# A change to a kernel

A Trainium2 kernel in raw Bass. Each change is traced through the code before it is run; then its result is given, and at the end why.

## The inputs

From the reference program:

~~~python
kernel_name = 'mk_adj_resnorm_d1_adj_r2_044b35'
_drawn_inputs = setup_inputs
def setup_inputs(seed: int=0):
    np.random.seed(seed)
    _w = jnp.asarray
    def _rec_inputs():
        import jax
        import jax.numpy as jnp
        _gk = jax.random.key(seed)
        x = -0.0005207 + 1.001 * jax.random.normal(jax.random.fold_in(_gk, 1), (4096, 128), jnp.float32)
        _a = jax.random.bernoulli(jax.random.fold_in(_gk, 2), 0.00390625, (4096, 4096))
        adj = _a.astype(jnp.int32)
        return (x, adj)
    x, adj = _rec_inputs()
    def _L0_gnn_setup():
        import jax, jax.numpy as jnp
        import numpy as np
        N = 4096
        IN_F = 128
        OUT_F = 128
        ALPHA = 0.2
        NEG_INF = -1000000000000.0
        def _xavier(key, shape, gain=1.414):
            fan_in, fan_out = (shape[0], shape[1])
            bound = gain * np.sqrt(6.0 / (fan_in + fan_out))
            return jax.random.uniform(key, shape, jnp.float32, -bound, bound)
        key = jax.random.key(seed)
        k1, k2, k3, k4 = jax.random.split(key, 4)
        inp = jax.random.normal(k1, (N, IN_F), jnp.float32)
        adj = jax.random.randint(k2, (N, N), 0, 2, jnp.int32)
        W = _xavier(k3, (IN_F, OUT_F))
        a = _xavier(k4, (2 * OUT_F, 1))
        return {'inp': inp, 'adj': adj, 'W': W, 'a': a}
    _L0_gnn_all = _L0_gnn_setup()
    _L0_gnn_in = {k: v for k, v in _L0_gnn_all.items() if k in ('W', 'a')}
    del _L0_gnn_all
    return {'x': x, 'adj': adj, 'L0_gnn_W': _L0_gnn_in['W'], 'L0_gnn_a': _L0_gnn_in['a']}
def setup_inputs(seed=0):
    import zlib
    import numpy as np
    out = dict(_drawn_inputs(seed))
    spreads = {}
    factors = {}
    for name, (base, spread) in spreads.items():
        noise = np.random.default_rng([zlib.crc32(name.encode()), seed]).standard_normal(out[name].shape)
        drawn = base * np.exp(spread * noise) if base else spread * noise
        out[name] = jnp.asarray(drawn.astype(out[name].dtype))
    for name, factor in factors.items():
        out[name] = (out[name] * factor).astype(out[name].dtype)
    return out
~~~

## The kernel

This version passes the check below. Parts that the changes do not touch are left out, as marked.

~~~python
from contextlib import ExitStack
import numpy as np
import concourse.bass as bass
from concourse import mybir
F32 = mybir.dt.float32
BF16 = mybir.dt.bfloat16
I32 = mybir.dt.int32
ALU = mybir.AluOpType
ACT = mybir.ActivationFunctionType
AX = mybir.AxisListType
P = 128
N = 4096
TILES = 8
ROWS = TILES * P
HALF = ROWS // 2
CHUNKS = N // ROWS
STEPS = N // P
PAIR = 2
UNITS = STEPS // PAIR
ADJ_RING = 4
BODY = ADJ_RING
TURNS = UNITS // BODY
MASK_RING = BODY
P_RING = PAIR * BODY
TAIL = (range(0, 2), range(2, 4), range(4, 6), range(6, 7), range(7, 8))
GROUPS = len(TAIL)
GROUPED = 8
LAST_SLOT = P + 2
TINY = float(np.finfo(np.float32).tiny)
WARMING = 7
TOTALS_AT = 7
EXP_AT = 1
RESIDUAL_AT, MOMENTS_AT, RESULT_AT = 3, 4, 6
CUT_AT, TURN_AT, TURNED_AT = 1, 2, 7
YW = P + 1
HW = P + 2
YS = 132
BANK = 512
SLOT = 256
ALPHA = 0.2
LIFT = 60.0
CUT = float(np.exp(np.float64(LIFT + 1.0)))
OPEN = 1.0e27
EPS = 1e-5
FIRST = 2 * P
PIECES = ((0, FIRST), (FIRST, ROWS), (ROWS, 2 * ROWS), (2 * ROWS, 3 * ROWS), (3 * ROWS, 4 * ROWS))
R_PIECES = (slice(0, FIRST), slice(ROWS - FIRST, ROWS), slice(FIRST, ROWS - FIRST))
Y_GROUP = 4
def gat_layer(nc, x_rows, x_cols, packed, adj, out, r_dram):
    with ExitStack() as ctx:
        def sb(name, shape, dt=F32):
            return ctx.enter_context(nc.sbuf_tensor(name, shape, dt))
        def sem(name):
            return ctx.enter_context(nc.semaphore(name))
        xT = sb("xT", [P, N])
# ... lines 56 to 82 left out
        p_ring = sb("p_ring", [P, P_RING, ROWS])
# ... lines 84 to 86 left out
        scale = sb("scale", [P, TILES])
# ... lines 88 to 91 left out
        resid = sb("resid", [P, ROWS])
        stats = sb("stats", [P, TILES, 6])
        moments = sb("moments", [P, TILES, 2])
        eps_col = sb("eps_col", [P, 1])
        var_eps = sb("var_eps", [P, TILES])
        power = sb("power", [P, TILES])
        rstd = sb("rstd", [P, TILES])
        res = sb("res", [P, 2, ROWS])
        floored = sb("floored", [P, TILES])
        open_h = sb("open_h", [P, ROWS])
        mean_exp = sb("mean_exp", [P, P])
        mean_part = sb("mean_part", [P, P])
        lonely = sb("lonely", [P, P])
        ps = ctx.enter_context(nc.psum_tensor("ps", [P, 8 * BANK], F32))
        def acc(chunk):
            half = (chunk % 2) * 4 * BANK
            return ps[:, half:half + 4 * BANK].rearrange("p (n c) -> p n c", c=SLOT)
        def sums(c, tiles):
            if c == CHUNKS - 1 and tiles[0] in (0, TILES - 1):
                bank = ps[:, 4 * BANK:4 * BANK + 3 * LAST_SLOT].rearrange("p (n c) -> p n c", c=LAST_SLOT)
                return bank[:, 0:2] if tiles[0] == 0 else bank[:, 2:3]
            return acc(c)[:, tiles[0]:tiles[-1] + 1]
        def sums_of(c, n):
            if c == CHUNKS - 1 and n in (0, 1):
                return sums(c, TAIL[0])[:, n]
            return sums(c, range(n, n + 1))[:, 0]
        y3 = y[:, :].rearrange("p (t c) -> p t c", c=YS)
        f = y3[:, :, P]
        wa_ps = ps[:, BANK:BANK + 2]
        max_ps = ps[:, BANK:BANK + P]
        s1_ps = (ps[:, 3 * BANK:3 * BANK + FIRST], ps[:, 2 * BANK:2 * BANK + FIRST], ps[:, BANK:2 * BANK])
        r_turned_ps = ps[0:STEPS, 4 * BANK:4 * BANK + P]
        hsum_ps = ps[:, 5 * BANK:5 * BANK + P]
        warm_ps = ps[:, 0:BANK]
        w_landed = sem("w_landed")
# ... lines 127 to 130 left out
        stored = [sem("stored0"), sem("stored1")]
# ... lines 132 to 164 left out
        mask_ready = sem("mask_ready")
        p_ready = sem("p_ready")
        piece_ready = sem("piece_ready")
        p_used = sem("p_used")
# ... lines 169 to 177 left out
        stats_ready = sem("stats_ready")
        moments_ready = sem("moments_ready")
        var_ready = sem("var_ready")
        rstd_ready = sem("rstd_ready")
        res_ready = sem("res_ready")
        last_res_ready = sem("last_res_ready")
        mean_exp_ready = sem("mean_exp_ready")
        mean_part_ready = sem("mean_part_ready")
        mean_low_ready = sem("mean_low_ready")
        lonely_ready = sem("lonely_ready")
        floor_ready = sem("floor_ready")
        last_scale_ready = sem("last_scale_ready")
        last_empty_found = sem("last_empty_found")
        last_open_ready = sem("last_open_ready")
        last_exp_ready = sem("last_exp_ready")
        last_x_ready = sem("last_x_ready")
        last_part_ready = sem("last_part_ready")
        last_resid_ready = sem("last_resid_ready")
        last_stats_ready = sem("last_stats_ready")
        last_moments_ready = sem("last_moments_ready")
        last_var_ready = sem("last_var_ready")
        last_rstd_ready = sem("last_rstd_ready")
        block = ctx.enter_context(nc.Block())
        @block.sync
        def _(sp):
            for i, (lo, hi) in enumerate(PIECES):
                sp.dma_start(xT[:, lo:hi], x_cols[:, lo:hi]).then_inc(xT_landed[i], 16)
            for k in range(PAIR):
                sp.dma_start(adj_ring[:, 0, k], adj[0][:, k]).then_inc(first_adj[k], 16)
            for s in range(1, ADJ_RING):
                sp.dma_start(adj_ring[:, s], adj[s]).then_inc(adj_landed[s], 16)
            with sp.Fori(1, CHUNKS * TURNS) as turn:
                for s in range(BODY):
                    sp.wait_ge(mask_ready, turn * BODY + (s - ADJ_RING + 1))
                    sp.dma_start(adj_ring[:, s], adj[bass.ds(turn * BODY + s, 1)].rearrange("u p k i -> p (u k) i")
                                 ).then_inc(adj_landed[s], 16)
            for g in range(GROUPS):
                cols = slice(TAIL[g][0] * P, (TAIL[g][-1] + 1) * P)
                sp.wait_ge(last_res_ready, g + 1)
                sp.dma_start(out[CHUNKS - 1][:, cols], res[:, (CHUNKS - 1) % 2, cols]).then_inc(last_stored, 16)
            sp.wait_ge(last_stored, 16 * GROUPS)
        @block.gpsimd
        def _(pool):
            pool.wait_ge(xsum_done, CHUNKS)
            nc.gpsimd.tensor_tensor(x_pair[:], x_part[:, 0:2], x_part[:, 2:4], ALU.add).then_inc(xsum_added, 1)
            pool.wait_ge(xsum_added, 1)
            nc.gpsimd.tensor_tensor(x_sum[:], x_pair[:, 0:1], x_pair[:, 1:2], ALU.add).then_inc(xsum_added, 1)
            pool.wait_ge(xsum_added, 2)
            pool.wait_ge(consts_set, 1)
            nc.gpsimd.tensor_scalar(x_sum_wide[:], ones_sq[:], x_sum[:], None, ALU.mult).then_inc(xsum_spread, 1)
            def make_y(tiles):
                nc.gpsimd.tensor_tensor(y3[:, tiles, 0:P], y3[:, tiles, 0:P],
                                        f[:, tiles].unsqueeze(2).broadcast_to([P, tiles.stop - tiles.start, P]), ALU.mult
                                        ).then_inc(y_ready, 1)
            pool.wait_ge(qf_ready, 2)
            pool.wait_ge(h_copied[0], 1)
            make_y(slice(0, 2))
            make_y(slice(2, Y_GROUP))
            pool.wait_ge(r_rows_ready, 1)
            pool.dma_start(r_dram, r_turned_sb[:]).then_inc(r_stored, 16)
            pool.wait_ge(r_stored, 16)
            r_line = r_dram.rearrange("t p -> (t p)").unsqueeze(0)
            pool.dma_start(r[:, ROWS:N], r_line[:, ROWS:N].broadcast_to([P, N - ROWS])).then_inc(r_landed, 16)
            for c in range(2):
                pool.dma_start(x_sb[:, c], x_rows[c]).then_inc(x_landed[c], 16)
            def rows_of(tensor, tiles):
                return tensor[:, tiles[0] * P:(tiles[-1] + 1) * P]
            def new_h(g, before, tiles):
                t = slice(tiles[0], tiles[-1] + 1)
                pool.wait_ge(scale_ready, g + 1)
                pool.wait_ge(num_ready, g + 1)
                if before:
                    pool.wait_ge(resid_ready, before)
                nc.gpsimd.tensor_tensor(rows_of(h_new, tiles).rearrange("p (n c) -> p n c", c=P),
                                        rows_of(num, tiles).rearrange("p (n c) -> p n c", c=P),
                                        scale[:, t].unsqueeze(2).broadcast_to([P, len(tiles), P]), ALU.mult
                                        ).then_inc(h_new_ready, 1)
            def inverse_deviation(g, before, tiles):
                t = slice(tiles[0], tiles[-1] + 1)
                pool.wait_ge(moments_ready, g + 1)
                nc.gpsimd.tensor_scalar(var_eps[:, t], moments[:, t, 1], EPS, None, ALU.add).then_inc(var_ready, 1)
                pool.wait_ge(var_ready, g + 1)
                if before:
                    pool.wait_ge(res_ready, before)
                nc.gpsimd.tensor_tensor(rstd[:, t], var_eps[:, t], power[:, t], ALU.pow).then_inc(rstd_ready, 1)
            for c in range(CHUNKS - 1):
                new_h(c, c, range(TILES))
                pool.wait_ge(part_ready, c + 1)
                if c + 2 < CHUNKS:
                    pool.dma_start(x_sb[:, c % 2], x_rows[c + 2]).then_inc(x_landed[c % 2], 16)
                inverse_deviation(c, c, range(TILES))
                pool.wait_ge(res_ready, c + 1)
                pool.dma_start(out[c], res[:, c % 2]).then_inc(stored[c % 2], 16)
            for g in range(GROUPS):
                t = slice(TAIL[g][0], TAIL[g][-1] + 1)
                pool.wait_ge(last_var_ready, g + 1)
                if g == 0:
                    pool.wait_ge(res_ready, CHUNKS - 1)
                nc.gpsimd.tensor_tensor(rstd[:, t], var_eps[:, t], power[:, t], ALU.pow).then_inc(last_rstd_ready, 1)
            pool.wait_ge(stored[0], 32)
            pool.wait_ge(stored[1], 16)
        @block.scalar
        def _(act):
            act.dma_start(weights[:], packed).then_inc(w_landed, 16)
            act.wait_ge(consts_set, 1)
            nc.scalar.activation(table_junk[:], eps_col[:], ACT.Exp)
            def sum_of_x(c):
                if c == 0:
                    act.wait_ge(xT_landed[0], 16)
                act.wait_ge(xT_landed[c + 1], 16)
                if c >= 1:
                    act.wait_ge(xsum_done, c)
                nc.scalar.activation(x_copy[:], xT[:, c * ROWS:(c + 1) * ROWS], ACT.Identity, accum_out=x_part[:, c:c + 1]
                                     ).then_inc(xsum_done, 1)
            def copy_h(c):
                act.wait_ge(h_summed, c + 1)
                act.wait_ge(scores_copied, c + 1)
                nc.scalar.copy(y3[:, c * TILES:(c + 1) * TILES, 0:P], acc(c)[:, :, 0:P]).then_inc(h_copied[1], 1)
            sum_of_x(0)
            sum_of_x(1)
# ... lines 298 to 301 left out
            def first_rows(piece):
                act.wait_ge(s1_summed, piece + 1)
                nc.scalar.activation(r[:, R_PIECES[piece]], s1_ps[piece], ACT.Exp, bias=q_bias[:], scale=-(1.0 - ALPHA)
                                     ).then_inc(r_raw, 1)
            act.wait_ge(bias_ready, 1)
            first_rows(0)
            act.wait_ge(scores_copied, CHUNKS)
            nc.scalar.activation(q[:], s2, ACT.Exp, bias=q_bias[:], scale=1.0 - ALPHA).then_inc(qf_ready, 1)
            act.wait_ge(bias_ready, 2)
            nc.scalar.activation(f, s2, ACT.Exp, bias=f_bias[:], scale=ALPHA).then_inc(qf_ready, 1)
            first_rows(1)
            first_rows(2)
            def mask(s, landed):
                act.wait_ge(adj_landed[s], landed)
                nc.scalar.activation(mask_ring[:, s], adj_ring[:, s], ACT.Relu, scale=OPEN).then_inc(mask_ready, 1)
            def scale_y(t, column):
                return nc.scalar.activation(y3[:, t, 0:P], y3[:, t, 0:P], ACT.Copy, scale=column)
            def first_y(group):
                act.wait_ge(qf_ready, 2)
                act.wait_ge(h_copied[0], group // 4 + 1)
                act.wait_ge(h_copied[1], 2)
                for t in range(group * Y_GROUP, (group + 1) * Y_GROUP):
                    u = scale_y(t, y3[:, t, P:P + 1])
                u.then_inc(y_scaled, 1)
            def exp_of_h(g, before, tiles):
                cols = slice(tiles[0] * P, (tiles[-1] + 1) * P)
                act.wait_ge(h_new_ready, g + 1)
                if before:
                    act.wait_ge(part_ready, before)
                nc.scalar.activation(exp_h[:, cols], h_new[:, cols], ACT.Exp).then_inc(exp_ready, 1)
            for k in range(PAIR):
                act.wait_ge(adj_landed[1], 16)
                if k == 1:
                    act.wait_ge(first_mask, PAIR)
                m = nc.scalar.activation(mask_ring[:, 1, k], adj_ring[:, 1, k], ACT.Relu, scale=OPEN)
                if k == 0:
                    m.then_inc(second_mask, 1)
                else:
                    m.then_inc(mask_ready, 2)
            first_y(1)
            mask(2, 16)
            first_y(2)
            mask(3, 16)
            first_y(3)
            act.wait_ge(scores_copied, CHUNKS)
            nc.scalar.activation(r_cols[:], s1, ACT.Exp, bias=q_bias[:], scale=-(1.0 - ALPHA)).then_inc(r_cols_raw, 1)
            def adj_count(turn, s):
                return turn * 16 if s == 0 else turn * 16 + 16
            def turn_of_masks(turn, exp_of=None, y_groups=()):
                for s in range(BODY):
                    act.wait_ge(p_ready, turn * (PAIR * BODY) + PAIR * (s - MASK_RING + 1))
                    mask(s, adj_count(turn, s))
                    if exp_of is not None and s == EXP_AT:
                        exp_of_h(exp_of, exp_of, range(TILES))
                    if s in y_groups:
                        first_y(y_groups[s])
# ... lines 358 to 360 left out
            for c in range(1, CHUNKS):
                turn_of_masks(c * TURNS)
                turn_of_masks(c * TURNS + 1, c - 1)
                with act.Fori(c * TURNS + 2, (c + 1) * TURNS) as turn:
                    turn_of_masks(turn)
            act.wait_ge(hsum_copied, 1)
            nc.scalar.activation(mean_exp[:], h_sum[:], ACT.Exp, scale=1.0 / N).then_inc(mean_exp_ready, 1)
            c = CHUNKS - 1
            for g in range(GROUPS):
                cols = slice(TAIL[g][0] * P, (TAIL[g][-1] + 1) * P)
                act.wait_ge(floor_ready, g + 1)
                nc.scalar.activation(open_h[:, cols].rearrange("p (n c) -> p n c", c=P), sums(c, TAIL[g])[:, :, 0:P], ACT.Relu
                                     ).then_inc(last_open_ready, 1)
                act.wait_ge(last_scale_ready, g + 1)
                act.wait_ge(part_ready, CHUNKS - 1)
                for n in TAIL[g]:
                    e = nc.scalar.activation(exp_h[:, n * P:(n + 1) * P], sums_of(c, n)[:, 0:P], ACT.Exp, scale=scale[:, n:n + 1])
                e.then_inc(last_exp_ready, 1)
        @block.vector
        def _(dve):
            nc.vector.memset(warm[:], 0.0).then_inc(warm_set, 1)
            nc.vector.memset(power[:], -0.5)
            nc.vector.memset(ones_sq[:], 1.0)
            nc.vector.memset(eps_col[:], EPS).then_inc(consts_set, 1)
            dve.wait_ge(wa_summed, 1)
            nc.vector.tensor_copy(w_ext[:, P:HW], wa_ps).then_inc(wa_set, 1)
            dve.wait_ge(wa_set, 1)
            dve.wait_ge(consts_set, 1)
            nc.vector.tensor_scalar(wa1_wide[:], ones_sq[:], w_ext[:, P + 1:HW], None, ALU.mult).then_inc(wa1_spread, 1)
            def copy_scores(c):
                dve.wait_ge(h_summed, c + 1)
                nc.vector.tensor_copy(scores[:, c * TILES:(c + 1) * TILES, :], acc(c)[:, :, P:HW]).then_inc(scores_copied, 1)
            def copy_h(c):
                nc.vector.tensor_copy(y3[:, c * TILES:(c + 1) * TILES, 0:P], acc(c)[:, :, 0:P]).then_inc(h_copied[0], 1)
            copy_scores(0)
            copy_h(0)
# ... lines 397 to 399 left out
            dve.wait_ge(scores_copied, CHUNKS - 1)
            nc.vector.reduce_max(part_max[:, 0:1], s2[:, 0:STEPS - TILES], AX.X).then_inc(part_max_done, 1)
            dve.wait_ge(part_max_done, 1)
            nc.vector.tensor_scalar(peak[:], ident, part_max[:, 0:1], None, ALU.mult).then_inc(peak_set, 1)
            dve.wait_ge(h_summed, CHUNKS)
            nc.vector.reduce_max(part_max[:, 1:2], acc(CHUNKS - 1)[:, :, P], AX.X).then_inc(part_max_done, 1)
            dve.wait_ge(peak_set, 1)
            dve.wait_ge(part_max_done, 2)
# ... lines 408 to 412 left out
            dve.wait_ge(top_found, 1)
            nc.vector.tensor_scalar(q_bias[:], top[:], -(1.0 - ALPHA), LIFT, ALU.mult, ALU.add).then_inc(bias_ready, 1)
            nc.vector.tensor_scalar(f_bias[:], top[:], -ALPHA, None, ALU.mult).then_inc(bias_ready, 1)
            def first_mask_of(k):
                dve.wait_ge(first_adj[k], 16)
                nc.vector.tensor_scalar(mask_ring[:, 0, k], adj_ring[:, 0, k], OPEN, 0.0, ALU.mult, ALU.max).then_inc(first_mask, 1)
            def weigh(rows, k, q_col):
                m = mask_ring[:, (k // PAIR) % MASK_RING, k % PAIR]
                nc.vector.scalar_tensor_tensor(p_ring[:, k % P_RING], rows, q_col, m, ALU.max, ALU.min).then_inc(p_ready, 1)
            first_mask_of(0)
            for piece, cols in enumerate(R_PIECES):
                dve.wait_ge(r_raw, piece + 1)
                nc.vector.tensor_scalar(r[:, cols], r[:, cols], CUT, None, ALU.min).then_inc(r_ready, 1)
                if piece == 0:
                    dve.wait_ge(qf_ready, 1)
# ... lines 428 to 430 left out
                nc.vector.scalar_tensor_tensor(p_ring[:, 0, cols], r[:, cols], q[:, 0:1], mask_ring[:, 0, 0, cols],
                                               ALU.max, ALU.min).then_inc(p_ready if last else piece_ready, 1)
            first_mask_of(1)
            def totals(c, g, before, tiles):
                a = acc(c)
                t = slice(tiles[0], tiles[-1] + 1)
                nc.vector.tensor_scalar(empty[:, t], a[:, t, P], 0.0, None, ALU.is_equal).then_inc(empty_found, 1)
                dve.wait_ge(empty_found, g + 1)
                nc.vector.scalar_tensor_tensor(total[:, t], empty[:, t], float(N), a[:, t, P], ALU.mult, ALU.add
# ... lines 440 to 443 left out
                for n in tiles:
                    if n == tiles[1]:
                        dve.wait_ge(total_done, g + 1)
                        nc.vector.reciprocal(scale[:, t], total[:, t]).then_inc(scale_ready, 1)
                    u = nc.vector.scalar_tensor_tensor(num[:, n * P:(n + 1) * P], h_sum[:], empty[:, n:n + 1], a[:, n, 0:P],
                                                       ALU.mult, ALU.add)
                u.then_inc(num_ready, 1)
            def residual(g, c, tiles):
                cols = slice(tiles[0] * P, (tiles[-1] + 1) * P)
                dve.wait_ge(exp_ready, g + 1)
                dve.wait_ge(x_landed[c % 2], 16 * (c // 2 + 1))
                nc.vector.scalar_tensor_tensor(part_sum[:, cols], exp_h[:, cols], 1.0, x_sb[:, c % 2, cols], ALU.min, ALU.add
                                               ).then_inc(part_ready, 1)
                dve.wait_ge(part_ready, g + 1)
                nc.vector.scalar_tensor_tensor(resid[:, cols], h_new[:, cols], 0.0, part_sum[:, cols], ALU.max, ALU.add
                                               ).then_inc(resid_ready, 1)
            def row_moments(g, tiles):
                dve.wait_ge(resid_ready, g + 1)
                for n in tiles:
                    u = nc.vector.bn_stats(stats[:, n], resid[:, n * P:(n + 1) * P])
                u.then_inc(stats_ready, 1)
                dve.wait_ge(stats_ready, g + 1)
                for n in tiles:
                    u = nc.vector.bn_aggr(moments[:, n], stats[:, n])
                u.then_inc(moments_ready, 1)
            def normalise(c, tiles):
                for n in tiles:
                    cols = slice(n * P, (n + 1) * P)
                    u = nc.vector.tensor_scalar(res[:, c % 2, cols], resid[:, cols], moments[:, n, 0:1], rstd[:, n:n + 1],
                                                ALU.subtract, ALU.mult)
                return u
            for c in range(CHUNKS):
# ... lines 476 to 478 left out
                for k in range(PAIR * BODY):
# ... lines 480 to 486 left out
                    elif step == PAIR + 1:
                        dve.wait_ge(mask_ready, 2)
                    elif step % PAIR == 0:
                        dve.wait_ge(mask_ready, step // PAIR + 1)
                    if step >= P_RING:
                        dve.wait_ge(p_used, step - P_RING + 1)
                    weigh(rows, k, q[:, k:k + 1])
                    if c >= 1 and k == TOTALS_AT:
                        dve.wait_ge(p_used, c * STEPS)
                        totals(c - 1, c - 1, c - 1, range(TILES))
                def turn_of_steps(turn, between):
                    for k in range(PAIR * BODY):
                        if k % PAIR == 0:
                            dve.wait_ge(mask_ready, turn * BODY + (c * UNITS + k // PAIR + 1))
                        dve.wait_ge(p_used, turn * (PAIR * BODY) + (c * STEPS + k - P_RING + 1))
                        weigh(rows, k, q[:, bass.ds(turn * (PAIR * BODY) + k, 1)])
                        if between:
                            between(k)
                def last_stages(k):
                    if k == RESIDUAL_AT:
                        residual(c - 1, c - 1, range(TILES))
                    if k == MOMENTS_AT:
                        row_moments(c - 1, range(TILES))
                    if k == RESULT_AT:
                        dve.wait_ge(rstd_ready, c)
                        if c - 1 >= 2:
                            dve.wait_ge(stored[(c - 1) % 2], 16 * ((c - 1) // 2))
                        normalise(c - 1, range(TILES)).then_inc(res_ready, 1)
                def turn_rows(k):
                    if k == CUT_AT:
                        dve.wait_ge(r_cols_raw, 1)
                        nc.vector.tensor_scalar(r_cols[:], r_cols[:], CUT, None, ALU.min).then_inc(r_cols_cut, 1)
                    if k == TURNED_AT:
                        dve.wait_ge(r_turned, 1)
                        nc.vector.tensor_copy(r_turned_sb[:], r_turned_ps).then_inc(r_rows_ready, 1)
                turn_of_steps(1, last_stages if c >= 1 else turn_rows)
                with dve.Fori(2, TURNS) as turn:
                    turn_of_steps(turn, None)
                if c == 0:
                    dve.wait_ge(hsum_summed, 1)
                    nc.vector.tensor_copy(h_sum[:], hsum_ps).then_inc(hsum_copied, 1)
            c = CHUNKS - 1
            dve.wait_ge(mean_exp_ready, 1)
            nc.vector.tensor_scalar(mean_part[:], h_sum[:], 1.0 / N, 0.0, ALU.mult, ALU.max).then_inc(mean_part_ready, 1)
            nc.vector.tensor_scalar(mean_exp[:], mean_exp[:], 1.0, 1.0, ALU.min, ALU.subtract).then_inc(mean_low_ready, 1)
            dve.wait_ge(mean_part_ready, 1)
            dve.wait_ge(mean_low_ready, 1)
            nc.vector.tensor_tensor(lonely[:], mean_part[:], mean_exp[:], ALU.add).then_inc(lonely_ready, 1)
            dve.wait_ge(lonely_ready, 1)
            dve.wait_ge(x_landed[c % 2], 16 * (c // 2 + 1))
            def last_totals(g):
                t = slice(TAIL[g][0], TAIL[g][-1] + 1)
                dve.wait_ge(last_sums, g + 1)
                if g == 0:
                    dve.wait_ge(h_new_ready, c)
                nc.vector.tensor_scalar(floored[:, t], sums(c, TAIL[g])[:, :, P], TINY, None, ALU.max).then_inc(floor_ready, 1)
                dve.wait_ge(floor_ready, g + 1)
                nc.vector.reciprocal(scale[:, t], floored[:, t]).then_inc(last_scale_ready, 1)
                nc.vector.tensor_scalar(empty[:, t], floored[:, t], TINY, None, ALU.is_equal).then_inc(last_empty_found, 1)
            def last_rows(g):
                dve.wait_ge(last_empty_found, g + 1)
                for n in TAIL[g]:
                    cols = slice(n * P, (n + 1) * P)
                    u = nc.vector.scalar_tensor_tensor(num[:, cols], lonely[:], empty[:, n:n + 1], x_sb[:, c % 2, cols],
                                                       ALU.mult, ALU.add)
                u.then_inc(last_x_ready, 1)
                cols = slice(TAIL[g][0] * P, (TAIL[g][-1] + 1) * P)
                dve.wait_ge(last_exp_ready, g + 1)
                dve.wait_ge(last_x_ready, g + 1)
                nc.vector.scalar_tensor_tensor(part_sum[:, cols], exp_h[:, cols], 1.0, num[:, cols], ALU.min, ALU.add
                                               ).then_inc(last_part_ready, 1)
                dve.wait_ge(last_part_ready, g + 1)
                dve.wait_ge(last_open_ready, g + 1)
                for n in TAIL[g]:
                    cols = slice(n * P, (n + 1) * P)
                    u = nc.vector.scalar_tensor_tensor(resid[:, cols], open_h[:, cols], scale[:, n:n + 1], part_sum[:, cols],
                                                       ALU.mult, ALU.add)
                u.then_inc(last_resid_ready, 1)
            def last_moments(g):
                t = slice(TAIL[g][0], TAIL[g][-1] + 1)
                dve.wait_ge(last_resid_ready, g + 1)
                for n in TAIL[g]:
                    u = nc.vector.bn_stats(stats[:, n], resid[:, n * P:(n + 1) * P])
                u.then_inc(last_stats_ready, 1)
                dve.wait_ge(last_stats_ready, g + 1)
                for n in TAIL[g]:
                    u = nc.vector.bn_aggr(moments[:, n], stats[:, n])
                u.then_inc(last_moments_ready, 1)
                dve.wait_ge(last_moments_ready, g + 1)
                nc.vector.tensor_scalar(var_eps[:, t], moments[:, t, 1], EPS, None, ALU.add).then_inc(last_var_ready, 1)
            for g in range(GROUPS + 1):
                if g < GROUPS:
                    last_totals(g)
                    last_rows(g)
                    last_moments(g)
                if g >= 1:
                    dve.wait_ge(last_rstd_ready, g)
                    if g == 1:
                        dve.wait_ge(stored[c % 2], 16)
                    normalise(c, TAIL[g - 1]).then_inc(last_res_ready, 1)
        @block.tensor
        def _(pe):
            pe.wait_ge(warm_set, 1)
            for _ in range(WARMING):
                nc.tensor.matmul(warm_ps, warm[:, 0:P], warm[:], start=True, stop=True)
            pe.wait_ge(w_landed, 16)
            nc.tensor.matmul(wa_ps, wT, a_sb, start=True, stop=True).then_inc(wa_summed, 1)
            for _ in range(2):
                nc.tensor.matmul(warm_ps, warm[:, 0:P], warm[:], start=True, stop=True)
# ... lines 596 to 613 left out
            def sum_rows(piece):
                lo, hi = R_PIECES[piece].start, R_PIECES[piece].stop
                for at in range(lo, hi, FIRST):
                    m = nc.tensor.matmul(s1_ps[piece][:, at - lo:at - lo + FIRST], wa1_wide[:], xT[:, at:at + FIRST],
                                         start=True, stop=True)
                m.then_inc(s1_summed, 1)
            sum_rows(0)
            pe.wait_ge(consts_set, 1)
            pe.wait_ge(peak_set, 2)
            nc.tensor.matmul(max_ps, ones_sq[:], peak[:], start=True, stop=True).then_inc(max_spread, 1)
            sum_rows(1)
            pe.wait_ge(top_found, 1)
            sum_rows(2)
            def add_up(c, k, tiles, y_tile, first):
                for n in tiles:
                    m = nc.tensor.matmul(sums_of(c, n)[:, 0:YW], p_ring[:, k % P_RING, n * P:(n + 1) * P], y_tile,
                                         start=(first and n % 2 == 0), stop=True, skip_group_check=True)
                return m
            for c in range(CHUNKS):
                if c == 1:
                    pe.wait_ge(hsum_copied, 1)
                if c >= 2:
                    pe.wait_ge(num_ready, c - 1)
                for k in range(PAIR * BODY):
                    tiles = range(TILES)
                    if c == 0 and k == 0:
# ... lines 640 to 647 left out
                    if c == 0 and k == Y_GROUP:
                        pe.wait_ge(y_scaled, 1)
                    pe.wait_ge(p_ready, c * STEPS + k + 1)
                    add_up(c, k, tiles, y3[:, k, 0:YW], k == 0).then_inc(p_used, 1)
                if c == 0:
                    for k in range(PAIR * BODY, 2 * PAIR * BODY):
                        if k % Y_GROUP == 0:
                            pe.wait_ge(y_scaled, k // Y_GROUP)
                        pe.wait_ge(p_ready, k + 1)
                        add_up(c, k, range(TILES), y3[:, k, 0:YW], False).then_inc(p_used, 1)
                        if k == PAIR * BODY + TURN_AT:
                            pe.wait_ge(r_cols_cut, 1)
                            pe.wait_ge(h_copied[1], 2)
                            pe.wait_ge(scores_copied, CHUNKS)
                            nc.tensor.transpose(r_turned_ps, r_cols[:], ident).then_inc(r_turned, 1)
                            pe.wait_ge(xsum_spread, 1)
                            nc.tensor.matmul(hsum_ps, x_sum_wide[:], w_ext[:, 0:P], start=True, stop=True
                                             ).then_inc(hsum_summed, 1)
                turns = TURNS - 1 if c == CHUNKS - 1 else TURNS
                with pe.Fori(2 if c == 0 else 1, turns) as turn:
                    for k in range(PAIR * BODY):
                        if c == 0 and k % Y_GROUP == 0:
                            pe.wait_ge(y_scaled, turn * (PAIR * BODY // Y_GROUP) + k // Y_GROUP)
                        pe.wait_ge(p_ready, turn * (PAIR * BODY) + (c * STEPS + k + 1))
                        add_up(c, k, range(TILES), y[:, bass.ds(turn * (PAIR * BODY * YS) + k * YS, YW)], False
                               ).then_inc(p_used, 1)
            c = CHUNKS - 1
            for k in range(STEPS - PAIR * BODY, STEPS - GROUPED):
                pe.wait_ge(p_ready, c * STEPS + k + 1)
                add_up(c, k, range(TILES), y3[:, k, 0:YW], False).then_inc(p_used, 1)
            for g in range(GROUPS):
                if TAIL[g][0] == TILES - 1:
                    pe.wait_ge(last_exp_ready, 1)
                for k in range(STEPS - GROUPED, STEPS):
                    if g == 0:
                        pe.wait_ge(p_ready, c * STEPS + k + 1)
                    m = add_up(c, k, TAIL[g], y3[:, k, 0:YW], False)
                m.then_inc(last_sums, 1)
def kernel(x, adj, L0_gnn_W, L0_gnn_a):
# ... lines 687 to 698 left out
    aps = [nc.dram_tensor(n, list(v.shape), mybir.dt.from_np(v.dtype), kind="ExternalInput").ap() for n, v in arrays.items()]
    out = nc.dram_tensor("out", [CHUNKS, P, ROWS], F32, kind="ExternalOutput").ap()
    r_dram = nc.dram_tensor("r_dram", [STEPS, P], F32, kind="Internal").ap()
# ... lines 702 to 705 left out
~~~

## The check

Each version is built for the chip and then run in the instruction-level simulator with its race detector on. The run must end, and the outputs must be finite and agree with the reference within bounds. A version can fail by a data race, a semaphore race, a deadlock, NaN or inf, wrong values, a read of memory that it has not written, or a refusal by the build. The simulator fills memory that was never written with NaN and refuses most reads of bytes that still belong to an earlier tile.

## Change 1, to the kernel above

~~~diff
--- before.py
+++ after.py
@@ -22,10 +22,12 @@
 TURNS = UNITS // BODY
 MASK_RING = BODY
 P_RING = PAIR * BODY
-TAIL = (range(0, 2), range(2, 4), range(4, 6), range(6, 7), range(7, 8))
+TAIL = (range(0, 3), range(3, 4), range(4, 5), range(5, 6), range(6, 7), range(7, 8))
 GROUPS = len(TAIL)
-GROUPED = 8
+LATE = 4
+GROUPED = P_RING + LATE
 LAST_SLOT = P + 2
+LAST_HOME = ((4, 0), (4, 1), (4, 2), (5, 0), (6, 0), (5, 1), (6, 1), (7, 0))
 TINY = float(np.finfo(np.float32).tiny)
 WARMING = 7
 TOTALS_AT = 7
@@ -102,19 +104,23 @@
         mean_exp = sb("mean_exp", [P, P])
         mean_part = sb("mean_part", [P, P])
         lonely = sb("lonely", [P, P])
+        minus_mean = sb("minus_mean", [P, TILES])
+        shift = sb("shift", [P, TILES])
         ps = ctx.enter_context(nc.psum_tensor("ps", [P, 8 * BANK], F32))
         def acc(chunk):
             half = (chunk % 2) * 4 * BANK
             return ps[:, half:half + 4 * BANK].rearrange("p (n c) -> p n c", c=SLOT)
-        def sums(c, tiles):
-            if c == CHUNKS - 1 and tiles[0] in (0, TILES - 1):
-                bank = ps[:, 4 * BANK:4 * BANK + 3 * LAST_SLOT].rearrange("p (n c) -> p n c", c=LAST_SLOT)
-                return bank[:, 0:2] if tiles[0] == 0 else bank[:, 2:3]
-            return acc(c)[:, tiles[0]:tiles[-1] + 1]
+        def last_sums_of(tiles):
+            bank, slot = LAST_HOME[tiles[0]]
+            at = bank * BANK + slot * LAST_SLOT
+            return ps[:, at:at + len(tiles) * LAST_SLOT].rearrange("p (n c) -> p n c", c=LAST_SLOT)
         def sums_of(c, n):
-            if c == CHUNKS - 1 and n in (0, 1):
-                return sums(c, TAIL[0])[:, n]
-            return sums(c, range(n, n + 1))[:, 0]
+            return last_sums_of(range(n, n + 1))[:, 0] if c == CHUNKS - 1 else acc(c)[:, n]
+        def p_of(c, k):
+            if c == CHUNKS - 1 and k >= STEPS - LATE:
+                at = (k - (STEPS - LATE)) * ROWS
+                return xT[:, at:at + ROWS]
+            return p_ring[:, k % P_RING]
         y3 = y[:, :].rearrange("p (t c) -> p t c", c=YS)
         f = y3[:, :, P]
         wa_ps = ps[:, BANK:BANK + 2]
@@ -181,6 +187,7 @@
         rstd_ready = sem("rstd_ready")
         res_ready = sem("res_ready")
         last_res_ready = sem("last_res_ready")
+        final_res_ready = sem("final_res_ready")
         mean_exp_ready = sem("mean_exp_ready")
         mean_part_ready = sem("mean_part_ready")
         mean_low_ready = sem("mean_low_ready")
@@ -196,7 +203,10 @@
         last_stats_ready = sem("last_stats_ready")
         last_moments_ready = sem("last_moments_ready")
         last_var_ready = sem("last_var_ready")
+        final_var_ready = sem("final_var_ready")
+        minus_mean_ready = sem("minus_mean_ready")
         last_rstd_ready = sem("last_rstd_ready")
+        shift_ready = sem("shift_ready")
         block = ctx.enter_context(nc.Block())
         @block.sync
         def _(sp):
@@ -213,7 +223,10 @@
                                  ).then_inc(adj_landed[s], 16)
             for g in range(GROUPS):
                 cols = slice(TAIL[g][0] * P, (TAIL[g][-1] + 1) * P)
-                sp.wait_ge(last_res_ready, g + 1)
+                if g < GROUPS - 1:
+                    sp.wait_ge(last_res_ready, g + 1)
+                else:
+                    sp.wait_ge(final_res_ready, 1)
                 sp.dma_start(out[CHUNKS - 1][:, cols], res[:, (CHUNKS - 1) % 2, cols]).then_inc(last_stored, 16)
             sp.wait_ge(last_stored, 16 * GROUPS)
         @block.gpsimd
@@ -268,12 +281,21 @@
                 inverse_deviation(c, c, range(TILES))
                 pool.wait_ge(res_ready, c + 1)
                 pool.dma_start(out[c], res[:, c % 2]).then_inc(stored[c % 2], 16)
+            pool.wait_ge(res_ready, CHUNKS - 1)
             for g in range(GROUPS):
                 t = slice(TAIL[g][0], TAIL[g][-1] + 1)
-                pool.wait_ge(last_var_ready, g + 1)
-                if g == 0:
-                    pool.wait_ge(res_ready, CHUNKS - 1)
+                if g < GROUPS - 1:
+                    pool.wait_ge(last_moments_ready, g + 1)
+                    nc.gpsimd.tensor_scalar(var_eps[:, t], moments[:, t, 1], EPS, None, ALU.add).then_inc(last_var_ready, 1)
+                    nc.gpsimd.tensor_scalar(minus_mean[:, t], moments[:, t, 0], -1.0, None, ALU.mult).then_inc(minus_mean_ready, 1)
+                    pool.wait_ge(last_var_ready, g + 1)
+                else:
+                    pool.wait_ge(final_var_ready, 1)
                 nc.gpsimd.tensor_tensor(rstd[:, t], var_eps[:, t], power[:, t], ALU.pow).then_inc(last_rstd_ready, 1)
+                if g < GROUPS - 1:
+                    pool.wait_ge(minus_mean_ready, g + 1)
+                    pool.wait_ge(last_rstd_ready, g + 1)
+                    nc.gpsimd.tensor_tensor(shift[:, t], minus_mean[:, t], rstd[:, t], ALU.mult).then_inc(shift_ready, 1)
             pool.wait_ge(stored[0], 32)
             pool.wait_ge(stored[1], 16)
         @block.scalar
@@ -369,13 +391,22 @@
             for g in range(GROUPS):
                 cols = slice(TAIL[g][0] * P, (TAIL[g][-1] + 1) * P)
                 act.wait_ge(floor_ready, g + 1)
-                nc.scalar.activation(open_h[:, cols].rearrange("p (n c) -> p n c", c=P), sums(c, TAIL[g])[:, :, 0:P], ACT.Relu
+                nc.scalar.activation(open_h[:, cols].rearrange("p (n c) -> p n c", c=P), last_sums_of(TAIL[g])[:, :, 0:P], ACT.Relu
                                      ).then_inc(last_open_ready, 1)
                 act.wait_ge(last_scale_ready, g + 1)
                 act.wait_ge(part_ready, CHUNKS - 1)
                 for n in TAIL[g]:
                     e = nc.scalar.activation(exp_h[:, n * P:(n + 1) * P], sums_of(c, n)[:, 0:P], ACT.Exp, scale=scale[:, n:n + 1])
                 e.then_inc(last_exp_ready, 1)
+                if g >= 1:
+                    act.wait_ge(shift_ready, g)
+                    if g == 1:
+                        act.wait_ge(stored[c % 2], 16)
+                    for n in TAIL[g - 1]:
+                        cols = slice(n * P, (n + 1) * P)
+                        u = nc.scalar.activation(res[:, c % 2, cols], resid[:, cols], ACT.Identity, bias=shift[:, n:n + 1],
+                                                 scale=rstd[:, n:n + 1])
+                    u.then_inc(last_res_ready, 1)
         @block.vector
         def _(dve):
             nc.vector.memset(warm[:], 0.0).then_inc(warm_set, 1)
@@ -416,9 +447,11 @@
             def first_mask_of(k):
                 dve.wait_ge(first_adj[k], 16)
                 nc.vector.tensor_scalar(mask_ring[:, 0, k], adj_ring[:, 0, k], OPEN, 0.0, ALU.mult, ALU.max).then_inc(first_mask, 1)
-            def weigh(rows, k, q_col):
+            def weigh(rows, k, q_col, p_tile=None):
                 m = mask_ring[:, (k // PAIR) % MASK_RING, k % PAIR]
-                nc.vector.scalar_tensor_tensor(p_ring[:, k % P_RING], rows, q_col, m, ALU.max, ALU.min).then_inc(p_ready, 1)
+                if p_tile is None:
+                    p_tile = p_ring[:, k % P_RING]
+                nc.vector.scalar_tensor_tensor(p_tile, rows, q_col, m, ALU.max, ALU.min).then_inc(p_ready, 1)
             first_mask_of(0)
             for piece, cols in enumerate(R_PIECES):
                 dve.wait_ge(r_raw, piece + 1)
@@ -520,12 +553,18 @@
                         dve.wait_ge(r_turned, 1)
                         nc.vector.tensor_copy(r_turned_sb[:], r_turned_ps).then_inc(r_rows_ready, 1)
                 turn_of_steps(1, last_stages if c >= 1 else turn_rows)
-                with dve.Fori(2, TURNS) as turn:
+                with dve.Fori(2, TURNS - 1 if c == CHUNKS - 1 else TURNS) as turn:
                     turn_of_steps(turn, None)
                 if c == 0:
                     dve.wait_ge(hsum_summed, 1)
                     nc.vector.tensor_copy(h_sum[:], hsum_ps).then_inc(hsum_copied, 1)
             c = CHUNKS - 1
+            for k in range(STEPS - PAIR * BODY, STEPS):
+                if k % PAIR == 0:
+                    dve.wait_ge(mask_ready, c * UNITS + k // PAIR + 1)
+                if k < STEPS - LATE:
+                    dve.wait_ge(p_used, c * STEPS + k - P_RING + 1)
+                weigh(r[:, c * ROWS:(c + 1) * ROWS], k, q[:, k:k + 1], p_of(c, k))
             dve.wait_ge(mean_exp_ready, 1)
             nc.vector.tensor_scalar(mean_part[:], h_sum[:], 1.0 / N, 0.0, ALU.mult, ALU.max).then_inc(mean_part_ready, 1)
             nc.vector.tensor_scalar(mean_exp[:], mean_exp[:], 1.0, 1.0, ALU.min, ALU.subtract).then_inc(mean_low_ready, 1)
@@ -539,7 +578,7 @@
                 dve.wait_ge(last_sums, g + 1)
                 if g == 0:
                     dve.wait_ge(h_new_ready, c)
-                nc.vector.tensor_scalar(floored[:, t], sums(c, TAIL[g])[:, :, P], TINY, None, ALU.max).then_inc(floor_ready, 1)
+                nc.vector.tensor_scalar(floored[:, t], last_sums_of(TAIL[g])[:, :, P], TINY, None, ALU.max).then_inc(floor_ready, 1)
                 dve.wait_ge(floor_ready, g + 1)
                 nc.vector.reciprocal(scale[:, t], floored[:, t]).then_inc(last_scale_ready, 1)
                 nc.vector.tensor_scalar(empty[:, t], floored[:, t], TINY, None, ALU.is_equal).then_inc(last_empty_found, 1)
@@ -563,7 +602,6 @@
                                                        ALU.mult, ALU.add)
                 u.then_inc(last_resid_ready, 1)
             def last_moments(g):
-                t = slice(TAIL[g][0], TAIL[g][-1] + 1)
                 dve.wait_ge(last_resid_ready, g + 1)
                 for n in TAIL[g]:
                     u = nc.vector.bn_stats(stats[:, n], resid[:, n * P:(n + 1) * P])
@@ -572,18 +610,16 @@
                 for n in TAIL[g]:
                     u = nc.vector.bn_aggr(moments[:, n], stats[:, n])
                 u.then_inc(last_moments_ready, 1)
-                dve.wait_ge(last_moments_ready, g + 1)
-                nc.vector.tensor_scalar(var_eps[:, t], moments[:, t, 1], EPS, None, ALU.add).then_inc(last_var_ready, 1)
-            for g in range(GROUPS + 1):
-                if g < GROUPS:
-                    last_totals(g)
-                    last_rows(g)
-                    last_moments(g)
-                if g >= 1:
-                    dve.wait_ge(last_rstd_ready, g)
-                    if g == 1:
-                        dve.wait_ge(stored[c % 2], 16)
-                    normalise(c, TAIL[g - 1]).then_inc(last_res_ready, 1)
+            for g in range(GROUPS):
+                last_totals(g)
+                last_rows(g)
+                last_moments(g)
+            n = TILES - 1
+            dve.wait_ge(last_moments_ready, GROUPS)
+            nc.vector.tensor_scalar(var_eps[:, n:], moments[:, n:, 1], EPS, None, ALU.add).then_inc(final_var_ready, 1)
+            dve.wait_ge(last_rstd_ready, GROUPS)
+            dve.wait_ge(stored[c % 2], 16)
+            normalise(c, TAIL[-1]).then_inc(final_res_ready, 1)
         @block.tensor
         def _(pe):
             pe.wait_ge(warm_set, 1)
@@ -626,8 +662,9 @@
             sum_rows(2)
             def add_up(c, k, tiles, y_tile, first):
                 for n in tiles:
-                    m = nc.tensor.matmul(sums_of(c, n)[:, 0:YW], p_ring[:, k % P_RING, n * P:(n + 1) * P], y_tile,
-                                         start=(first and n % 2 == 0), stop=True, skip_group_check=True)
+                    slot = LAST_HOME[n][1] if c == CHUNKS - 1 else n % 2
+                    m = nc.tensor.matmul(sums_of(c, n)[:, 0:YW], p_of(c, k)[:, n * P:(n + 1) * P], y_tile,
+                                         start=(first and slot == 0), stop=True, skip_group_check=True)
                 return m
             for c in range(CHUNKS):
                 if c == 1:
@@ -663,7 +700,7 @@
                             pe.wait_ge(xsum_spread, 1)
                             nc.tensor.matmul(hsum_ps, x_sum_wide[:], w_ext[:, 0:P], start=True, stop=True
                                              ).then_inc(hsum_summed, 1)
-                turns = TURNS - 1 if c == CHUNKS - 1 else TURNS
+                turns = (STEPS - GROUPED) // (PAIR * BODY) if c == CHUNKS - 1 else TURNS
                 with pe.Fori(2 if c == 0 else 1, turns) as turn:
                     for k in range(PAIR * BODY):
                         if c == 0 and k % Y_GROUP == 0:
@@ -672,12 +709,14 @@
                         add_up(c, k, range(TILES), y[:, bass.ds(turn * (PAIR * BODY * YS) + k * YS, YW)], False
                                ).then_inc(p_used, 1)
             c = CHUNKS - 1
-            for k in range(STEPS - PAIR * BODY, STEPS - GROUPED):
+            for k in range((STEPS - GROUPED) // (PAIR * BODY) * PAIR * BODY, STEPS - GROUPED):
                 pe.wait_ge(p_ready, c * STEPS + k + 1)
                 add_up(c, k, range(TILES), y3[:, k, 0:YW], False).then_inc(p_used, 1)
             for g in range(GROUPS):
-                if TAIL[g][0] == TILES - 1:
-                    pe.wait_ge(last_exp_ready, 1)
+                if LAST_HOME[TAIL[g][0]] == (5, 1):
+                    pe.wait_ge(last_exp_ready, 2)
+                if LAST_HOME[TAIL[g][0]] == (6, 1):
+                    pe.wait_ge(last_exp_ready, 3)
                 for k in range(STEPS - GROUPED, STEPS):
                     if g == 0:
                         pe.wait_ge(p_ready, c * STEPS + k + 1)
~~~

### Trace

1. Hunks in order.
- Constants: TAIL has six groups (tiles 0-2, 3, 4, 5, 6, 7), GROUPS=6, LATE=4, GROUPED=12, and LAST_HOME gives each tile a bank and slot.
- Buffers: minus_mean and shift, 32 bytes per partition each. last_sums_of replaces sums; p_of puts steps 28..31 of chunk 3 in xT.
- Semaphores: final_res_ready, final_var_ready, minus_mean_ready, shift_ready.
- sp: the last store waits on final_res_ready.
- pool: var_eps, minus_mean, rstd, shift for groups 0..4; rstd only for group 5.
- act: Identity normalise of group g-1 after group g's exps.
- dve: weigh takes a target; Fori is cut by one turn for chunk 3; the last 8 steps are unrolled; the tail normalises only group 5.
- pe: start by slot, p_of operand, turns=(32-12)//8=2, leftover range(16,20), new waits before tiles 5 and 6.

2. Constants: N=4096, STEPS=32, UNITS=16, TURNS=4, P_RING=8. PE in chunk 3 covers k 0..7, Fori(1,2) covers 8..15, range(16,20) covers 16..19, and the groups cover 20..31. That is 32 steps, each once. DVE covers 0..7 (first loop), 8..15 (turn 1), Fori(2,3) for 16..23, then range(24,32). Complete.

3. Is p data overwritten while the groups still need it? Steps 20..27 stay in p_ring slots 4,5,6,7,0,1,2,3; steps 28..31 go to xT columns 0..4095 in four ROWS blocks. xT is [P,4096], so the blocks fit. DVE waits for k=24..27: p_used >= 96+k-7, so k=27 needs 116. PE increments through k=19: 96+20=116. This closes; k=24 needs 113, which is step 16 used, the former holder of slot 0. Steps 28..31 need no slot wait. No deadlock.

4. Who still reads xT when DVE writes it? The readers are act sum_of_x, PE sum_rows and the h matmuls (partly in left-out lines). All PE reads precede chunk 0's accumulations in the PE queue. DVE waits on p_used >= 116 before k=28, and PE matmuls complete in program order, by the Trainium skill's TensorE page, so p_used covers them. For act, xsum_done reaches pool, xsum_spread is waited by PE before the hsum matmul, and hsum_summed is waited by DVE. pool's first wait is xsum_done >= CHUNKS, so all four reads are covered. The xT DMA loads landed before those reads. The dtype is F32 like p_ring, so the matmul operand types agree.

5. PSUM homes: LAST_SLOT=130, three slots take 390 of 512. Bank 4: tiles 0,1,2; bank 5: 3,5; bank 6: 4,6; bank 7: 7. The slice for tiles 0..2 starts at 2048 and spans 390 columns, reshaped (3,130); index P=128 is within it. A tile-7 slice ends at 3584+130, in bounds.

6. Start flags at k=0 of chunk 3: order n=0..7. Tile 0 start clears bank 4; tiles 1, 2 do not start, bits clear, overwrite. Tile 3 slot 0 starts bank 5; tile 4 starts bank 6; tile 5 (5,1) comes after tile 3; tile 6 (6,1) after tile 4; tile 7 starts bank 7. The second slots are disjoint columns, 130..258. So each start comes first in its bank. The left-out lines at c==0 and k==0 also call add_up; there c is 0 and slot=n%2, as before.

7. Do chunk 3's writes to banks 4-7 meet chunk 1's readers? PE waits num_ready >= c-1=2 before chunk 3, which is chunk 1's totals done. num is the last read of acc(1) in totals, and the earlier reads on DVE precede it in a FIFO queue; total_done is waited before scale. The empty read is waited through empty_found. Closed.

8. Bank conflicts in the tail. Group 0 (bank 4) sums all 12 steps, then last_sums=1. PE then writes tile 3 in bank 5 (group 1), tile 4 in bank 6 (group 2), tile 5 in bank 5 (group 3), tile 6 in bank 6, tile 7 in bank 7. Readers of group 1 in bank 5: DVE floored, act Relu, act exp. PE waits last_exp_ready >= 2 before tile 5; the second increment is group 1's exp. Act's Relu precedes it, and floored precedes via floor_ready. For bank 6, tile 6 waits last_exp_ready >= 3, group 2's exp. Group 0's reads of bank 4 meet no PE write then. Act against DVE: the floored read precedes act's Relu by floor_ready, and later DVE steps read SBUF only. Group 3's floored on bank 5 follows last_sums 4, itself after exp 2. Closed.

9. Could those PE waits deadlock? last_exp_ready 2 needs act's g=1 exp, which comes after act's g=0 only; the shift_ready wait follows the g=1 exp. For 3: act must pass g=1's normalise, needing shift_ready 1 and stored[1] 16. shift 1 needs pool with last_moments 1, given by DVE's g=0, which needs exp 1 and open 1. stored[1] >= 16 is chunk 1's store, long issued by pool. DVE g=1 needs last_exp 2, available before act's shift wait. Act at g=5 waits shift_ready 5, from last_moments 5, given by DVE g=4 needing exp 5. No cycle.

10. The pool loop: for g=0..4, last_moments_ready g+1, then var_eps, minus_mean, wait last_var_ready g+1, pow, wait minus_mean g+1 and rstd g+1, shift. Both moments and results are SBUF [P,n] operands, legal on GpSimd. For g=5 it waits final_var_ready 1. last_var_ready is then only pool's, counts 1..5; last_rstd_ready counts 1..6. DVE waits last_rstd_ready >= 6 for the final normalise. Single producer each, in sequence.

11. Is the pool overwrite of var_eps, rstd, moments ordered with chunk 2? pool waits res_ready 3 first, so DVE's normalise(2) has finished. Does DVE overwrite moments before the pool reads chunk 2's? DVE's chunk-2 normalise waited rstd_ready 3. Does `bn_aggr` in the tail write moments read by normalise(2) on DVE itself, same queue? Same order as before, with many waits between. Closed.

12. act reads rstd for group g-1 after shift_ready g: pool waited last_rstd_ready before shift, so rstd is complete. resid for group g-1: last_moments_ready g follows stats, which waited last_resid_ready g. act through shift_ready is transitive. res slot c%2=1: stored[1] >= 16 covers chunk 1's store; earlier normalise writes of res[1] were chunk 1's. Pool's final waits want stored[0] 32 and stored[1] 16, consistent with stores 0,2 and 1.

13. last_res_ready: the increment is on the last activation of each group, and ScalarE is strict FIFO; group 0 has three tiles. Counts 1..5, matched by sp g+1 for g 0..4; g=5 waits final_res_ready. last_stored needs 16*6=96, awaited only in total. Values: Identity gives rstd*resid - mean*rstd, the same normalisation. Identity with [P,1] scale and bias fits the Trainium skill's ScalarE page, and Identity is already used for sum_of_x; Copy and Relu with Exp too, as fillers.

14. DVE's final: var_eps[:, 7:] shape [P,1] with moments[:, 7:, 1] [P,1], after last_moments 6. pool's pow for g=5 waits it. The power of neighbouring columns is not touched. DVE's normalise of tile 7 reads moments, rstd, resid, all waited, and stored[1].

15. exp_h, open_h, num writes: act's exp_h needs part_ready 3. Does DVE's tail num write race pool's chunk-2 new_h read? last_totals g=0 waits h_new_ready 3, before last_rows. scale overwrite is covered by the same wait. Resid written at g=0: chunk 2's normalise on DVE itself, with completions waited elsewhere: the chain res_ready is not waited by DVE, but the order is unchanged from the passing code.

16. mask ring in the last turn: k=24..31 even k waits mask_ready 48+k//2+1, so k=30 needs 64. Act's loops: mask(s) for the last turn waits p_ready turn*8+2(s-3), and weigh still increments p_ready for xT targets. m for k=24..31 uses slots 0..3, right. r columns 3072..4096 are static; the left-out rows line should match them. PE's group 0 waits p_ready 96+k+1 up to 128 and sees all. PE's p_used stops at 116; other p_used waiters beyond that are none printed for chunk 3.

17. Does any DVE wait before k=24 demand more of p_used? Turn 2 steps k=16..23 need at most 96+16=112, PE reaches it in range(8,16). totals at chunk 3 uses c*STEPS=96. Closed.

18. Forecast. The riskiest new access is the write of weights into xT while early readers might be pending; it closes with `dve.wait_ge(p_used, c * STEPS + k - P_RING + 1)` and, for act's reads, `dve.wait_ge(hsum_summed, 1)` behind xsum_done. The second is the two slots shared in banks 5 and 6, closed by the last_exp_ready waits. Left-out lines in kernel, totals and PE's setup remain unseen. Nothing printed fails, so a pass is expected.

Verdict before the run: it passes the check (chance of passing: 86 in 100).

### Result

The version passed the check. It also gave the right result on a Trainium2 chip.

## Why change 1 passed

A near version failed with a semaphore race:

~~~text
SemaphoreRace: DVE (I-1397) increments semaphore 184:last_var_ready from 5 to 6 and is not ordered after Pool (I-212)'s wait for it >= 5, which can be met by Pool (I-209) (incremented it to 5) and also by this update: on hardware the wait may pass after either.
~~~

From that version to this one:

~~~diff
--- before.py
+++ after.py
@@ -204,4 +204,5 @@
         last_moments_ready = sem("last_moments_ready")
         last_var_ready = sem("last_var_ready")
+        final_var_ready = sem("final_var_ready")
         minus_mean_ready = sem("minus_mean_ready")
         last_rstd_ready = sem("last_rstd_ready")
@@ -288,5 +289,7 @@
                     nc.gpsimd.tensor_scalar(var_eps[:, t], moments[:, t, 1], EPS, None, ALU.add).then_inc(last_var_ready, 1)
                     nc.gpsimd.tensor_scalar(minus_mean[:, t], moments[:, t, 0], -1.0, None, ALU.mult).then_inc(minus_mean_ready, 1)
-                pool.wait_ge(last_var_ready, g + 1)
+                    pool.wait_ge(last_var_ready, g + 1)
+                else:
+                    pool.wait_ge(final_var_ready, 1)
                 nc.gpsimd.tensor_tensor(rstd[:, t], var_eps[:, t], power[:, t], ALU.pow).then_inc(last_rstd_ready, 1)
                 if g < GROUPS - 1:
@@ -614,5 +617,5 @@
             n = TILES - 1
             dve.wait_ge(last_moments_ready, GROUPS)
-            nc.vector.tensor_scalar(var_eps[:, n:], moments[:, n:, 1], EPS, None, ALU.add).then_inc(last_var_ready, 1)
+            nc.vector.tensor_scalar(var_eps[:, n:], moments[:, n:, 1], EPS, None, ALU.add).then_inc(final_var_ready, 1)
             dve.wait_ge(last_rstd_ready, GROUPS)
             dve.wait_ge(stored[c % 2], 16)
~~~

The place that could most easily break is the last group's variance. Groups 0 to 4 form `var_eps` on Pool; only tile 7's is formed on DVE.

In the near version both engines incremented `last_var_ready`, five times from Pool and once from DVE. The wait just before DVE's increment is for `last_moments_ready` at `GROUPS`, which DVE raises itself. DVE's earlier wait for `last_exp_ready` at 6, behind ScalarE's wait for `shift_ready` at 4, puts it after Pool's waits for 1 to 4, but nothing puts it after Pool's wait for 5 or after Pool's fifth increment. The message names exactly this: DVE (I-1397) takes the semaphore from 5 to 6 unordered after Pool (I-212)'s wait for 5, which Pool (I-209) or that update can meet. Likely this is group 4's wait, so the power could be taken before group 4's variance was written.

The rule, from the message: an increment that can also meet a wait must be ordered after that wait or after the increments that the wait counted.

In this version DVE's instruction ends in `.then_inc(final_var_ready, 1)`, and Pool's `else` branch has `pool.wait_ge(final_var_ready, 1)`. `last_var_ready` has Pool as its sole producer, counting 1 to 5. The same split holds for results: ScalarE raises `last_res_ready` five times, DVE raises `final_res_ready` once, and `sp` waits for each by name.

The trace in hindsight. Step 10 decided it: "last_var_ready is then only pool's, counts 1..5". That is the line between this version and the near one, though step 18 ranked the `xT` write and the shared banks as riskier. Step 13 closed the twin split of `last_res_ready`.

Step 11 has false words: "the pool overwrite of var_eps, rstd, moments". Pool only reads `moments`; DVE's `bn_aggr` writes it.

Steps 4, 7 and 16 rested partly on left-out lines, and step 6's claim that the left-out lines at `c == 0` "also call add_up" is a guess. The pass settles those doubts for the simulator's run, and the chip run gave the right result; neither shows every schedule.

To carry over. When part of a stage moves to another engine, list the engines that increment each of its semaphores; where a second engine's increment could meet an earlier wait and nothing orders it after that wait or after the increments that the wait counted, a race follows, and a separate semaphore removes it.
